# A change to a kernel

A Trainium2 kernel in raw Bass. Each change is traced through the code before it is run; then its result is given, and at the end why.

## The inputs

From the reference program:

~~~python
kernel_name = 'mk_seq_preln_d1_jaxref_r8_30298d'
_drawn_inputs = setup_inputs
def setup_inputs(seed: int=0):
    np.random.seed(seed)
    _w = jnp.asarray
    def _L0_attn_setup():
        import jax, jax.numpy as jnp
        import numpy as np
        D_MODEL = 128
        N_HEADS = 16
        D_HEAD = D_MODEL // N_HEADS
        B, L = (2, 256)
        key = jax.random.key(seed)
        ks = jax.random.split(key, 9)
        s = 1.0 / np.sqrt(D_MODEL)
        inp = {'x': jax.random.normal(ks[0], (B, L, D_MODEL), dtype=jnp.float32)}
        for i, name in enumerate(['wq', 'wk', 'wv', 'wo']):
            inp[name + '_w'] = jax.random.normal(ks[1 + 2 * i], (D_MODEL, D_MODEL), dtype=jnp.float32) * s
            inp[name + '_b'] = jax.random.normal(ks[2 + 2 * i], (D_MODEL,), dtype=jnp.float32) * 0.01
        return inp
    _L0_attn_in = _L0_attn_setup()
    def _L0_ffn_setup():
        import jax, jax.numpy as jnp
        import numpy as np
        NUM_EXPERTS = 8
        TOP_K = 2
        key = jax.random.key(seed)
        ks = jax.random.split(key, 6)
        B, S, D, H, E = (4, 128, 128, 256, NUM_EXPERTS)
        x = jax.random.normal(ks[0], (B, S, D), dtype=jnp.float32)
        Wg = jax.random.normal(ks[1], (D, E), dtype=jnp.float32) * 0.02
        W1 = jax.random.normal(ks[2], (E, D, H), dtype=jnp.float32) * 0.02
        b1 = jax.random.normal(ks[3], (E, H), dtype=jnp.float32) * 0.02
        W2 = jax.random.normal(ks[4], (E, H, D), dtype=jnp.float32) * 0.02
        b2 = jax.random.normal(ks[5], (E, D), dtype=jnp.float32) * 0.02
        return {'x': x, 'Wg': Wg, 'W1': W1, 'b1': b1, 'W2': W2, 'b2': b2}
    _L0_ffn_in = _L0_ffn_setup()
    _d = {'L0_attn_x': _L0_attn_in['x'], 'L0_attn_wq_w': _L0_attn_in['wq_w'], 'L0_attn_wq_b': _L0_attn_in['wq_b'], 'L0_attn_wk_w': _L0_attn_in['wk_w'], 'L0_attn_wk_b': _L0_attn_in['wk_b'], 'L0_attn_wv_w': _L0_attn_in['wv_w'], 'L0_attn_wv_b': _L0_attn_in['wv_b'], 'L0_attn_wo_w': _L0_attn_in['wo_w'], 'L0_attn_wo_b': _L0_attn_in['wo_b'], 'L0_ffn_Wg': _L0_ffn_in['Wg'], 'L0_ffn_W1': _L0_ffn_in['W1'], 'L0_ffn_b1': _L0_ffn_in['b1'], 'L0_ffn_W2': _L0_ffn_in['W2'], 'L0_ffn_b2': _L0_ffn_in['b2']}
    _x0 = _d['L0_attn_x']
    _d['L0_attn_x'] = jax.random.normal(jax.random.fold_in(jax.random.key(seed), 1), (8, 512, 128), dtype=_x0.dtype)
    del _x0
    return _d
def setup_inputs(seed=0):
    import zlib
    import numpy as np
    out = dict(_drawn_inputs(seed))
    spreads = {}
    factors = {'L0_attn_wq_b': 5.877,
     'L0_attn_wk_b': 8.0,
     'L0_attn_wv_b': 8.0,
     'L0_attn_wo_b': 200.0,
     'L0_ffn_Wg': 21.42,
     'L0_ffn_W1': 24.238,
     'L0_ffn_b1': 178.831,
     'L0_ffn_W2': 8.0,
     'L0_ffn_b2': 200.0}
    for name, (base, spread) in spreads.items():
        noise = np.random.default_rng([zlib.crc32(name.encode()), seed]).standard_normal(out[name].shape)
        drawn = base * np.exp(spread * noise) if base else spread * noise
        out[name] = jnp.asarray(drawn.astype(out[name].dtype))
    for name, factor in factors.items():
        out[name] = (out[name] * factor).astype(out[name].dtype)
    return out
~~~

## The kernel

This version passes the check below. Parts that the changes do not touch are left out, as marked.

~~~python
from contextlib import ExitStack
import concourse.bass as bass
from concourse import mybir
ALU = mybir.AluOpType
ACT = mybir.ActivationFunctionType
AX_X = mybir.AxisListType.X
F32 = mybir.dt.float32
BF16 = mybir.dt.bfloat16
I32 = mybir.dt.int32
U32 = mybir.dt.uint32
P = 128
HEADS = 16
DH = P // HEADS
EPS = 1e-5
def wait(eng, sem, value, most=None):
    if isinstance(value, int):
        value = value if most is None else min(value, most)
        if value <= 0:
            return
    eng.wait_ge(sem, value)
# ... lines 21 to 26 left out
def preln_linear_attention_moe(nc, x, w_qkv, b_qkvo, w_o, w_gate, w1, b1, w2, b2, out):
    B, L, D = x.shape
    E, _, H = w1.shape
    T = L // P
    N = B * T
    TOKENS = N * P
# ... lines 33 to 54 stand in the diff
    AHEAD = [range(0, T), range(T, 3 * T), range(3 * T, N)]
    assert D == P and T == 4 and H == HC * P
    with ExitStack() as ctx:
        def sb(name, shape, dt=F32):
            return ctx.enter_context(nc.sbuf_tensor(name, shape, dt))
# ... lines 60 to 76 stand in the diff
        bias_high = sb("bias_high", [P, 4 * D], BF16)
# ... lines 78 to 89 left out
        x_sb = sb("x_sb", [P, N * D])
# ... lines 91 to 97 left out
        back = sb("back", [P, N * K * D])
# ... lines 99 to 111 left out
        rows = sb("rows", [P, N, K, ROW])
# ... lines 113 to 118 left out
        top = sb("top", [P, T, E])
        top_i = sb("top_i", [P, T, E], U32)
        pick = sb("pick", [P, T, K, E])
# ... lines 122 to 147 stand in the diff
        hT = sb("hT", [P, W, HC, P])
        y_sb = sb("y_sb", [P, G, D])
        ps = ctx.enter_context(nc.psum_tensor("ps", [P, 8, 512], F32))
# ... lines 151 to 155 left out
        ps_T1 = ps[:, 6, 0:P]
        ps_qT = ps[:, 6, P:2 * P]
        ps_oT = ps[:, 6, 2 * P:3 * P]
# ... lines 159 to 166 stand in the diff
        ps_lg_last = ps[:, 1, 2 * D:2 * D + T * E].rearrange("p (t e) -> p t e", t=T)
# ... lines 168 to 175 stand in the diff
        eps_done, first_done = sem("eps_done"), sem("first_done")
        stats_raw, stats_done, log1_done, rstd_done, norm_done = sem("stats_raw"), sem("stats_done"), sem("log1_done"), sem("rstd_done"), sem("norm_done")
        xn_done, T1_done, xnT_done = sem("xn_done"), sem("T1_done"), sem("xnT_done")
        qkv_mm, qkv_done, qT_mm, qT_done = sem("qkv_mm"), sem("qkv_done"), sem("qT_mm"), sem("qT_done")
        outer_pool, outer_dve, run_done, kv_done, state_done = sem("outer_pool"), sem("outer_dve"), sem("run_done"), sem("kv_done"), sem("state_done")
        prod_done, o_done, oT_mm, oT_done = sem("prod_done"), sem("o_done"), sem("oT_mm"), sem("oT_done")
# ... lines 182 to 186 left out
        rows_done, T2_done, xn2T_done, lg_mm = sem("rows_done"), sem("T2_done"), sem("xn2T_done"), sem("lg_mm")
        gmax_done, shift_done, exp_done, gsum_done = sem("gmax_done"), sem("shift_done"), sem("exp_done"), sem("gsum_done")
        expert_done, grec_done, top_done, topi_done = sem("expert_done"), sem("grec_done"), sem("top_done"), sem("topi_done")
# ... lines 190 to 202 stand in the diff
        def tile(g):
# ... lines 204 to 213 stand in the diff
            return ap.rearrange("p (h a) -> p h a", h=HEADS)
        def bcast(ap):
# ... lines 216 to 224 stand in the diff
        def read(engine, numbers, most):
            return nc.values_load_multi_w_load_instructions(
                numbers, engines=[engine], min_val=0, max_val=most,
                skip_runtime_bounds_check_because="the table's steps bound them")[1]
        def block_step(stages, k):
            for lag, stage in stages:
                if 0 <= k - lag < BLOCKS:
# ... lines 232 to 239 stand in the diff
                return sp.dma_start(x_sb[:, b * T * D:(b + 1) * T * D].rearrange("p (t d) -> p t d", t=T), x_t[b])
            load_x(0).then_inc(x_in[0], 16)
            sp.dma_start(wqkv_sb[:, :], w_qkv).then_inc(w_qkv_in, 16)
# ... lines 243 to 247 left out
            sp.dma_start(w1_sb[:, :].rearrange("d (e h) -> d e h", e=E), w1.rearrange("e d h -> d e h")).then_inc(w_ffn, 16)
            sp.dma_start(b1_col[:, :], b1).then_inc(w_ffn, 16)
            for c in range(HC):
# ... lines 251 to 286 stand in the diff
            pool.wait_ge(fills, 1)
            pool.affine_select(out=ident[:, :], in_=ident[:, :], compare_op=ALU.not_equal, fill=1.0,
                               base=0, pattern=[[-1, P]], channel_multiplier=1).then_inc(ident_done, 1)
            pool.wait_ge(fills, N_FILLS)
            pool.affine_select(out=causal[:, :], in_=causal[:, :], compare_op=ALU.is_ge, fill=0.0,
                               base=0, pattern=[[1, P]], channel_multiplier=-1).then_inc(masks_done, 1)
            hm = heads(headmask[:, :])
            pool.affine_select(out=hm, in_=hm, compare_op=ALU.is_ge, fill=0.0,
                               base=0, pattern=[[-DH, HEADS], [0, DH]], channel_multiplier=1).then_inc(masks_done, 1)
            pool.affine_select(out=earlier[:, :], in_=earlier[:, :], compare_op=ALU.is_ge, fill=0.0,
                               base=-1, pattern=[[1, P]], channel_multiplier=-1).then_inc(consts, 1)
            pool.wait_ge(masks_done, 2)
            pool.affine_select(out=hm, in_=hm, compare_op=ALU.is_ge, fill=0.0,
# ... lines 300 to 311 stand in the diff
                wait(pool, qkv_done, g + 1)
                wait(pool, run_done, g + 1 - OUTER_RING)
                k = heads(qkv[:, g % QKV_RING, D:2 * D]).unsqueeze(2).to_broadcast([P, HEADS, DH, DH])
                v = heads(qkv[:, g % QKV_RING, 2 * D:3 * D]).unsqueeze(3).to_broadcast([P, HEADS, DH, DH])
# ... lines 316 to 327 stand in the diff
                wait(pool, chosen_done, g + 1)
# ... lines 329 to 333 left out
            def b2_split(g):
# ... lines 335 to 344 left out
                elif g == 9:
# ... lines 346 to 349 left out
                    pool.tensor_copy(b2_parts[32:33, :], b2_middle[32:33, :]).then_inc(b2_done, 1)
# ... lines 351 to 371 stand in the diff
            for part in range(3):
                act.dma_start(bias_bc[32 * part:32 * part + 1, :], b_qkvo.rearrange("(one n) -> one n", one=1)).then_inc(bias_in, 16)
# ... lines 374 to 399 left out
            def shift2_out(g):
                wait(act, rstd2_done, g + 1)
                act.activation(norm2[:, g, 1:2], mean2[:, g:g + 1], ACT.Identity, scale=norm2[:, g, 0:1]).then_inc(norm2_done, 1)
            def chosen(g):
# ... lines 404 to 413 stand in the diff
                wait(act, T1_done, g + 1 - RING)
                act.activation(xn[:, g % RING, :], tile(g), ACT.Identity, bias=norm[:, g, 1:2],
# ... lines 416 to 458 left out
            def xn2T_out(g):
                wait(act, T2_done, g + 1)
                wait(act, lg_mm, g + 1 - RING)
# ... lines 462 to 468 stand in the diff
            def xT_out(n):
# ... lines 470 to 521 left out
            xn2T_out(N - 2)
# ... lines 523 to 534 stand in the diff
            dve.memset(eps[:, :], EPS).then_inc(eps_done, 1)
            dve.memset(ident[:, :], 0.0).then_inc(fills, 1)
# ... lines 537 to 543 stand in the diff
            dve.memset(picked[:, 0, T, :], 0.0).then_inc(before_done, 1)
# ... lines 545 to 613 left out
            def softmax_end(g):
                if g % T < T - 1:
                    return
                b = g // T
                wait(dve, exp_done, b + 1)
                wait(dve, chosen_done, T * b)
                for u in range(T):
                    dve.max(top[:, u, :], expd[:, u, :]).then_inc(top_done, 1)
                dve.tensor_reduce(gsum[:, :], expd[:, :, :], AX_X, ALU.add).then_inc(gsum_done, 1)
                for u in range(T):
                    wait(dve, top_done, T * b + u + 1)
                    apart(dve)
                    dve.max_index(top_i[:, u, :], top[:, u, :], expd[:, u, :]).then_inc(topi_done, 1)
                wait(dve, topi_done, g + 1)
                wait(dve, expert_done, 1)
                if g + STATE_AFTER < N - 2:
                    wait(dve, kv_done, states(g + STATE_AFTER))
                numbers_e = ps_expert if g + STATE_AFTER < N - 2 else expert_no[:, :]
                dve.tensor_tensor(pick[:, :, :, :], top_i[:, :, 0:K].unsqueeze(3).to_broadcast([P, T, K, E]),
                                  numbers_e.unsqueeze(1).unsqueeze(1).to_broadcast([P, T, K, E]),
                                  ALU.is_equal).then_inc(pick_done, 1)
                wait(dve, gsum_done, b + 1)
                dve.reciprocal(grec[:, :], gsum[:, :]).then_inc(grec_done, 1)
                wait(dve, pick_done, b + 1)
                with nc.allow_low_precision("zero or one is exact in bfloat16"):
                    dve.tensor_reduce(picked[:, b, 0:T, :], pick[:, :, :, :].rearrange("p t k e -> p t e k"),
                                      AX_X, ALU.add).then_inc(picked_done, 1)
# ... lines 641 to 647 stand in the diff
                    return
# ... lines 649 to 669 left out
            mean1_out(2)
# ... lines 671 to 677 stand in the diff
                nonlocal steps
# ... lines 679 to 752 stand in the diff
            def w1_out(n):
                if n == 0:
                    dve.wait_ge(w_ffn, (2 + HC) * 16)
                wait(dve, h_mm, n + 1 - W)
# ... lines 757 to 764 stand in the diff
            for s in range(-2, N):
# ... lines 766 to 775 stand in the diff
# ... lines 776 to 779 left out
# ... lines 780 to 800 stand in the diff
# ... lines 801 to 873 left out
            def rank(g):
                if g % T < T - 1:
# ... lines 876 to 882 stand in the diff
                wait(pe, placeof_done, b)
                pe.matmul(ps_place, earlier[:, :], picked[:, b, 0:T, :], start=True, stop=False, skip_group_check=True)
                for u in range(T - 1):
# ... lines 886 to 894 stand in the diff
                    pe.matmul(ps[:, 2, 0:P], ident[:, :], ident[:, :], start=True, stop=True)
            pe.wait_ge(ident_done, 1)
            unread(9)
# ... lines 898 to 910 stand in the diff
# ... lines 911 to 989 left out
# ... lines 990 to 1001 stand in the diff
# ... lines 1002 to 1011 left out
            rank(N - T - 1)
# ... lines 1013 to 1022 stand in the diff
# ... lines 1023 to 1044 left out
~~~

## The check

Each version is built for the chip and then run in the instruction-level simulator with its race detector on. The run must end, and the outputs must be finite and agree with the reference within bounds. A version can fail by a data race, a semaphore race, a deadlock, NaN or inf, wrong values, a read of memory that it has not written, or a refusal by the build. The simulator fills memory that was never written with NaN and refuses most reads of bytes that still belong to an earlier tile.

## Change 1, to the kernel above

~~~diff
--- before.py
+++ after.py
@@ -33,22 +33,22 @@
     HC = H // P
     OUTER = D * DH
     K = 2
-    ROW = D + 2
-    REGION = TOKENS + P
+    ROW = D + 1
+    EARLY = 5
+    OFFSET = EARLY * L + 2 * P
+    REGION = TOKENS + 4 * P
     PAD_BLOCK = E * REGION
-    NOWHERE = K * TOKENS
     G = 16
     W = 4
     READ = 8
     STATE_AFTER = 7
-    BLOCKS = (K * TOKENS + E * (P - 1)) // P
-    EARLY = 5
-    FIRST = (K * EARLY * L - E * (P - 1)) // P
-    FIRST -= FIRST % READ
-    REST = BLOCKS - FIRST
-    GROUPS = (B - 2, B - 1, B)
-    QE = len(GROUPS) * E
-    CLOSING = [(b * T, T) for b in range(B - 1)] + [((B - 1) * T + u, T // 2) for u in range(0, T, T // 2)]
+    FIRST = (K * EARLY * L + E * (P - 1)) // P + 1
+    REST = (K * (B - EARLY) * L + E * (P - 1)) // P
+    BLOCKS = FIRST + REST
+    SIZE = (FIRST, REST)
+    QE = (EARLY * E, (B - EARLY) * E)
+    BEHIND = 10
+    CLOSING = [(b * T, T) for b in range(B - 1)] + [((B - 1) * T, T // 2), (N - 2, 1), (N - 1, 1)]
     RING = 4
     OUTER_RING = 4
     QKV_RING = 3 * T
@@ -60,17 +60,19 @@
         def sem(name):
             return ctx.enter_context(nc.semaphore(name))
         dispatched = nc.dram_tensor("dispatched", [PAD_BLOCK + P, ROW], F32, kind="Internal").ap()
-        returned = nc.dram_tensor("returned", [K * TOKENS, D], F32, kind="Internal").ap()
+        results = nc.dram_tensor("results", [PAD_BLOCK + P, D], F32, kind="Internal").ap()
         ident = sb("ident", [P, P])
         causal = sb("causal", [P, P])
         earlier = sb("earlier", [P, P], BF16)
         ones = sb("ones", [P, P], BF16)
         headmask = sb("headmask", [P, P])
         expert_no = sb("expert_no", [P, E])
-        region_of = sb("region_of", [1, QE])
-        region_h = sb("region_h", [P, E], BF16)
-        block_no = sb("block_no", [1, BLOCKS])
-        block_row = sb("block_row", [1, BLOCKS])
+        region_of = [sb(f"region_of{i}", [P, m]) for i, m in enumerate(QE)]
+        region_h = sb("region_h", [P, 2, E], BF16)
+        block_no = sb("block_no", [P, 1])
+        block_row = sb("block_row", [P, 1])
+        expert_step = sb("expert_step", [P, QE[0]])
+        one_row = sb("one_row", [P, QE[0]])
         padding = sb("padding", [P, ROW])
         wqkv_sb = sb("wqkv_sb", [P, 3 * D])
         bias_bc = sb("bias_bc", [P, 4 * D])
@@ -122,26 +124,22 @@
         picked = sb("picked", [P, B + 1, T + 1, E], BF16)
         place_of = sb("place_of", [P, T, K, E])
         slot = sb("slot", [P, N * K], I32)
-        cnt_i = sb("cnt_i", [1, QE], I32)
-        expert_step = sb("expert_step", [1, QE])
-        end_row = sb("end_row", [1, E], I32)
-        one_row = sb("one_row", [1, QE])
-        n_full = sb("n_full", [1, E])
-        end_full = sb("end_full", [1, E])
-        end_first = sb("end_first", [1, E + 1])
-        taken = sb("taken", [1, QE + E])
-        n_rest = sb("n_rest", [1, QE])
-        end_rest = sb("end_rest", [1, QE])
-        start_row = sb("start_row", [1, QE + 1])
-        jump = [sb(f"jump{i}", [1, m]) for i, m in enumerate((E, QE))]
-        past = [sb("past0", [1, FIRST, E])[:, :, :], bias_bc[0:1, 0:REST * QE // 2].bitcast(BF16).rearrange("p (m e) -> p m e", m=REST)]
-        skipped = [sb("skipped0", [1, FIRST, E])[:, :, :], sb("skipped1", [1, REST, QE])[:, :, :]]
-        row_f = [sb(f"row_f{i}", [1, m]) for i, m in enumerate((FIRST, REST))]
-        expert_f = [sb(f"expert_f{i}", [1, m]) for i, m in enumerate((FIRST, REST))]
-        row_at = [sb(f"row_at{i}", [1, m], I32) for i, m in enumerate((FIRST, REST))]
-        w1_at = [sb(f"w1_at{i}", [1, m], I32) for i, m in enumerate((FIRST, REST))]
-        b1_at = [sb(f"b1_at{i}", [1, m], I32) for i, m in enumerate((FIRST, REST))]
-        w2_at = [sb(f"w2_at{i}", [1, m], I32) for i, m in enumerate((FIRST, REST))]
+        end_row = sb("end_row", [1, 2, E], I32)
+        cnt_i = [sb(f"cnt_i{i}", [P, m], I32) for i, m in enumerate(QE)]
+        taken = [sb(f"taken{i}", [P, E + m]) for i, m in enumerate(QE)]
+        n_of = [sb(f"n_of{i}", [P, m]) for i, m in enumerate(QE)]
+        end_of = [sb(f"end_of{i}", [P, m]) for i, m in enumerate(QE)]
+        start_row = [sb(f"start_row{i}", [P, m + 1]) for i, m in enumerate(QE)]
+        jump = [sb(f"jump{i}", [P, m]) for i, m in enumerate(QE)]
+        steps_past = [sb(f"steps_past{i}", [P, m]) for i, m in enumerate(QE)]
+        rows_past = [sb(f"rows_past{i}", [P, m]) for i, m in enumerate(QE)]
+        expert_f = [sb(f"expert_f{i}", [P, 1]) for i in range(2)]
+        row_sum = [sb(f"row_sum{i}", [P, 1]) for i in range(2)]
+        row_f = [sb(f"row_f{i}", [P, 1]) for i in range(2)]
+        row_at = [sb(f"row_at{i}", [1, m], I32) for i, m in enumerate(SIZE)]
+        w1_at = [sb(f"w1_at{i}", [1, m], I32) for i, m in enumerate(SIZE)]
+        b1_at = [sb(f"b1_at{i}", [1, m], I32) for i, m in enumerate(SIZE)]
+        w2_at = [sb(f"w2_at{i}", [1, m], I32) for i, m in enumerate(SIZE)]
         xt = sb("xt", [P, G, ROW])
         xT = sb("xT", [P, W, P])
         w1_of = sb("w1_of", [P, W, H])
@@ -159,8 +157,8 @@
         ps_T2 = ps[:, 6, 3 * P:4 * P]
         ps_att = ps[:, 7, 0:P]
         ps_place = ps[:, 7, P:P + T * E].rearrange("p (t e) -> p t e", t=T)
-        ps_cnt = ps[0:1, 1, D + E:D + 2 * E]
-        ps_cnts = ps[0:1, 1, D + E:D + E + QE]
+        ps_cnt = [ps[:, 1, D + E:D + E + m] for m in QE]
+        ps_table = [ps[0:1, 6 + i, 0:2 * m].rearrange("p (two m) -> p two m", two=2) for i, m in enumerate(SIZE)]
         ps_qT_last = [ps[:, 0, 0:P], ps[:, 0, P:2 * P]]
         ps_att_last = [ps[:, 7, 0:P], ps[:, 5, 0:P], ps[:, 4, 0:P], ps[:, 5, 0:P]]
         ps_T2_last = [ps[:, 2, 0:P], ps[:, 3, 0:P]]
@@ -168,8 +166,8 @@
         ps_x = [ps[:, 2, 0:P], ps[:, 0, 0:P]]
         ps_h = [ps[:, 3 + u, 0:H] for u in range(2)]
         ps_y = [ps[:, 5 + u, 0:D] for u in range(2)]
-        passed, fills, ident_done, masks_done, ids_done, consts = (
-            sem("passed"), sem("fills"), sem("ident_done"), sem("masks_done"), sem("ids_done"), sem("consts"))
+        passed, fills, ident_done, masks_done, consts = (
+            sem("passed"), sem("fills"), sem("ident_done"), sem("masks_done"), sem("consts"))
         x_in = [sem(f"x_in{b}") for b in range(B)]
         w_qkv_in, w_o_in, w_g_in, w_ffn = sem("w_qkv_in"), sem("w_o_in"), sem("w_g_in"), sem("w_ffn")
         bias_in, bias_step, bias_done = sem("bias_in"), sem("bias_step"), sem("bias_done")
@@ -190,13 +188,15 @@
         chosen_done, pick_done, picked_done, before_done, place_mm = (
             sem("chosen_done"), sem("pick_done"), sem("picked_done"), sem("before_done"), sem("place_mm"))
         placeof_done, slot_done, dispatch_first, dispatch_rest = sem("placeof_done"), sem("slot_done"), sem("dispatch_first"), sem("dispatch_rest")
+        zeros_done, zeroed = sem("zeros_done"), sem("zeroed")
+        found_done, table_mm = sem("found_done"), sem("table_mm")
         cnt_mm, cnt_read, table_step, end_row_done, pads_done = sem("cnt_mm"), sem("cnt_read"), sem("table_step"), sem("end_row_done"), sem("pads_done")
         table_done = [sem("first_table_done"), sem("rest_table_done")]
         b2_in, b2_step, b2_done = sem("b2_in"), sem("b2_step"), sem("b2_done")
         xt_in = [sem(f"xt_in{t}") for t in range(G)]
         TX_done, xT_done, w1_done, h_mm, hT_done, y_mm, y_done = (
             sem("TX_done"), sem("xT_done"), sem("w1_done"), sem("h_mm"), sem("hT_done"), sem("y_mm"), sem("y_done"))
-        return_done = [sem(f"return_done{t}") for t in range(G)]
+        results_in = [sem(f"results_in{b}") for b in range(B)]
         back_in = [sem(f"back_in{u}") for u in range(len(CLOSING))]
         first_added, both_added = sem("first_added"), sem("both_added")
         stored = sem("stored")
@@ -204,10 +204,13 @@
             return x_sb[:, g * P:(g + 1) * P]
         def states(g):
             return (T - 1) * (g // T) + g % T if g >= 0 else 0
-        def returns(t, n):
-            return (n - t - 1) // G + 1 if n > t else 0
         def blocks_until(b):
-            return min((K * (b + 1) * L + E * (P - 1)) // P, BLOCKS)
+            first = b < EARLY
+            return (0 if first else FIRST) + (K * (b + 1 - (0 if first else EARLY)) * L + E * (P - 1)) // P
+        def batch_of(n):
+            return next(b for b in range(B) if b == B - 1 or n < blocks_until(b))
+        def blocks_of(b):
+            return sum(1 for n in range(BLOCKS) if batch_of(n) == b)
         def batches(g):
             return (g + 1) // T if g >= 0 else 0
         def heads(ap):
@@ -216,9 +219,10 @@
             return ap.partition_broadcast(P)
         x_t = x.rearrange("b (t p) d -> b p t d", p=P)
         out_t = out.rearrange("b (t p) d -> b p t d", p=P)
-        back_t = returned.rearrange("(b t p k) d -> b p t (k d)", b=B, t=T, k=K)
         N_FILLS = 6
-        N_CONSTS = 8
+        ZEROED = 16 * (PAD_BLOCK // (G * P) + 1)
+        ADDED_AT = (48, 58, 68, 78)
+        N_CONSTS = 14
         block = ctx.enter_context(nc.Block())
         def apart(eng):
             eng.sem_inc(passed, 1)
@@ -232,8 +236,9 @@
                     stage(k - lag)
         def numbers(table, n):
             part, at = (0, n) if n < FIRST else (1, n - FIRST)
-            last = min(at + READ, (FIRST, REST)[part])
-            return part, table[part][0:1, at:last]
+            return part, table[part][0:1, at:min(at + READ, SIZE[part])]
+        def reads(n):
+            return (n if n < FIRST else n - FIRST) % READ == 0
         @block.sync
         def _(sp):
             def load_x(b):
@@ -251,36 +256,47 @@
                 sp.dma_start(w2_sb[:, c, :].rearrange("p (e d) -> p e d", e=E),
                              w2[:, c * P:(c + 1) * P, :].rearrange("e p d -> p e d")).then_inc(w_ffn, 16)
             sp.dma_start(b2_bc[:, :], bcast(b2)).then_inc(b2_in, 16)
-            sp.wait_ge(consts, N_CONSTS)
             sp.wait_ge(fills, N_FILLS)
             sp.dma_start(dispatched[PAD_BLOCK:PAD_BLOCK + P, :], padding[:, :]).then_inc(pads_done, 16)
+            sp.wait_ge(zeros_done, 1)
+            for first in range(0, PAD_BLOCK, G * P):
+                sp.dma_start(results[first:first + G * P, :].rearrange("(p j) d -> p j d", j=G), y_sb[:, :, :]).then_inc(zeroed, 16)
+            sp.dma_start(results[PAD_BLOCK:PAD_BLOCK + P, :], y_sb[:, 0, :]).then_inc(zeroed, 16)
             row_of = {}
+            result_row = {}
+            def pad_ends(i):
+                sp.wait_ge(end_row_done, i + 1)
+                for row in read(mybir.EngineType.SP, end_row[0:1, i, 0:E], PAD_BLOCK):
+                    sp.dma_start(dispatched[bass.ds(row, P), :], padding[:, :]).then_inc(pads_done, 16)
             def load_block(n):
-                if n == FIRST:
-                    sp.wait_ge(end_row_done, 1)
-                    for row in read(mybir.EngineType.SP, end_row[0:1, 0:E], PAD_BLOCK):
-                        sp.dma_start(dispatched[bass.ds(row, P), :], padding[:, :]).then_inc(pads_done, 16)
-                if n % READ == 0:
+                if n == FIRST - 12:
+                    pad_ends(1)
+                if reads(n):
                     part, at = numbers(row_at, n)
                     sp.wait_ge(table_done[part], 4)
                     row_of.update(enumerate(read(mybir.EngineType.SP, at, PAD_BLOCK), n))
                 if n == 0:
+                    sp.wait_ge(pads_done, 16 * (E + 1))
                     sp.wait_ge(dispatch_first, 16 * K * T * EARLY)
                 if n == FIRST:
-                    sp.wait_ge(pads_done, 16 * (E + 1))
+                    sp.wait_ge(pads_done, 16 * (2 * E + 1))
                     sp.wait_ge(dispatch_rest, 16 * K * (N - T * EARLY))
-                wait(sp, return_done[n % G], 16 * (n // G))
+                wait(sp, y_done, n + 1 - G)
                 sp.dma_start(xt[:, n % G, :], dispatched[bass.ds(row_of[n], P), :]).then_inc(xt_in[n % G], 16)
-            for n in range(BLOCKS):
-                load_block(n)
-            for u, (g, tiles) in enumerate(CLOSING):
-                b = g // T
-                if b + 1 in GROUPS or b == 0:
-                    if g % T == 0:
-                        for t in range(G):
-                            sp.wait_ge(return_done[t], 16 * returns(t, blocks_until(max(b, GROUPS[0] - 1))))
-                sp.dma_start(back[:, g * K * D:(g + tiles) * K * D].rearrange("p (t f) -> p t f", t=tiles),
-                             back_t[b][:, g % T:g % T + tiles, :]).then_inc(back_in[u], 16)
+            def store_block(n):
+                if reads(n):
+                    part, at = numbers(row_at, n)
+                    result_row.update(enumerate(read(mybir.EngineType.SP, at, PAD_BLOCK), n))
+                if n == 0:
+                    sp.wait_ge(zeroed, ZEROED)
+                sp.wait_ge(y_done, n + 1)
+                sp.dma_start(results[bass.ds(result_row[n], P), :], y_sb[:, n % G, :]).then_inc(results_in[batch_of(n)], 16)
+            pad_ends(0)
+            for n in range(BLOCKS + BEHIND):
+                if n < BLOCKS:
+                    load_block(n)
+                if n >= BEHIND:
+                    store_block(n - BEHIND)
             sp.wait_ge(stored, 16 * len(CLOSING))
         @block.gpsimd
         def _(pool):
@@ -300,12 +316,12 @@
                                base=DH - 1, pattern=[[DH, HEADS], [0, DH]], channel_multiplier=-1).then_inc(masks_done, 1)
             pool.iota(expert_no[:, :], pattern=[[1, E]], base=0, channel_multiplier=0,
                       allow_small_or_imprecise_dtypes=True).then_inc(consts, 1)
-            pool.iota(region_of[:, :], pattern=[[0, len(GROUPS)], [REGION, E]], base=0, channel_multiplier=0,
+            for i in range(2):
+                pool.iota(region_of[i][:, :], pattern=[[0, QE[i] // E], [REGION, E]], base=i * OFFSET, channel_multiplier=0,
+                          allow_small_or_imprecise_dtypes=True).then_inc(consts, 1)
+            pool.iota(region_h[0:1, :, :], pattern=[[OFFSET, 2], [REGION, E]], base=0, channel_multiplier=0,
                       allow_small_or_imprecise_dtypes=True).then_inc(consts, 1)
-            pool.iota(region_h[0:1, :], pattern=[[REGION, E]], base=0, channel_multiplier=0,
-                      allow_small_or_imprecise_dtypes=True).then_inc(consts, 1)
-            pool.iota(rows[:, :, :, D:ROW].bitcast(I32), pattern=[[P * K, N], [1, K], [0, ROW - D]], base=0,
-                      channel_multiplier=K).then_inc(ids_done, 1)
+            pool.memset(y_sb[:, :, :], 0.0).then_inc(zeros_done, 1)
             def outer_product(g):
                 if g % 2:
                     return
@@ -316,12 +332,17 @@
                 pool.tensor_tensor(outer[:, g % OUTER_RING, :].rearrange("p (h b a) -> p h b a", h=HEADS, b=DH), k, v,
                                    ALU.mult).then_inc(outer_pool, 1)
                 if g == 0:
-                    pool.iota(padding[:, D:ROW].bitcast(I32), pattern=[[0, ROW - D]], base=NOWHERE, channel_multiplier=0).then_inc(consts, 1)
-                    pool.iota(block_no[:, :], pattern=[[1, BLOCKS]], base=0, channel_multiplier=0,
+                    pool.iota(block_no[:, :], pattern=[[0, 1]], base=0, channel_multiplier=1,
                               allow_small_or_imprecise_dtypes=True).then_inc(consts, 1)
-                    pool.iota(block_row[:, :], pattern=[[P, BLOCKS]], base=0, channel_multiplier=0,
+                    pool.iota(block_row[:, :], pattern=[[0, 1]], base=0, channel_multiplier=P,
                               allow_small_or_imprecise_dtypes=True).then_inc(consts, 1)
                     pool.memset(one_row[:, :], 1.0).then_inc(consts, 1)
+                    pool.memset(expert_step[:, :], 1.0).then_inc(consts, 1)
+                    pool.wait_ge(consts, 9)
+                    pool.memset(expert_step[:, :].rearrange("p (q e) -> p q e", e=E)[:, :, E - 1], float(1 - E)).then_inc(consts, 1)
+                    for i in range(2):
+                        pool.memset(taken[i][:, 0:E], 0.0).then_inc(consts, 1)
+                        pool.memset(start_row[i][:, QE[i]:QE[i] + 1], float(PAD_BLOCK)).then_inc(consts, 1)
             def dispatch(g):
                 wait(pool, slot_done, batches(g - g % T + T - 1))
                 wait(pool, rows_done, g + 1)
@@ -351,21 +372,23 @@
                     pool.wait_ge(b2_done, 2)
                     pool.tensor_tensor(b2_parts[64:65, :], b2_bc[64:65, :], b2_middle[64:65, :], ALU.subtract).then_inc(b2_done, 1)
                     pool.wait_ge(b2_done, 3)
-            def send_back(n):
-                wait(pool, y_done, n + 1)
+            def gather(g):
+                if g % T == 0:
+                    pool.wait_ge(results_in[g // T], 16 * blocks_of(g // T))
+                unit = next(u for u, (first, tiles) in enumerate(CLOSING) if first <= g < first + tiles)
                 apart(pool)
-                pool.indirect_dma_start(
-                    out=returned[:, :], out_offset=bass.IndirectOffsetOnAxis(ap=xt[:, n % G, D:D + 1].bitcast(I32), axis=0),
-                    in_=y_sb[:, n % G, :], in_offset=None,
-                    bounds_check=K * TOKENS - 1, oob_is_err=False).then_inc(return_done[n % G], 16)
+                for k in range(K):
+                    pool.indirect_dma_start(
+                        out=back[:, (g * K + k) * D:(g * K + k + 1) * D], out_offset=None, in_=results[:, :],
+                        in_offset=bass.IndirectOffsetOnAxis(ap=slot[:, g * K + k:g * K + k + 1], axis=0)).then_inc(back_in[unit], 16)
             for s in range(N + 16):
                 if s >= 16:
                     dispatch(s - 16)
                 if s < N:
                     outer_product(s)
                     b2_split(s)
-            for n in range(BLOCKS):
-                send_back(n)
+            for g in range(N):
+                gather(g)
         @block.scalar
         def _(act):
             act.wait_ge(bias_step, 1)
@@ -404,10 +427,9 @@
                 if g % T < T - 1:
                     return
                 b = g // T
-                wait(act, ids_done, 1)
                 wait(act, grec_done, b + 1)
                 for u in range(T):
-                    act.activation(rows[:, g + 1 - T + u, :, D + 1], top[:, u, 0:K], ACT.Identity,
+                    act.activation(rows[:, g + 1 - T + u, :, D], top[:, u, 0:K], ACT.Identity,
                                    scale=grec[:, u:u + 1]).then_inc(chosen_done, 1)
             def normalize(g):
                 wait(act, norm_done, 1 + (g >= AHEAD[1].start) + (g >= AHEAD[2].start))
@@ -462,7 +484,7 @@
                 act.activation(xn2T[:, g % RING, :], ps_T2 if g < N - 7 else ps_T2_last[g % 2], ACT.Identity).then_inc(xn2T_done, 1)
             bias_at = {}
             def bias_registers(n):
-                if n % READ == 0:
+                if reads(n):
                     part, at = numbers(b1_at, n)
                     act.wait_ge(table_done[part], 3)
                     bias_at.update(enumerate(read(mybir.EngineType.Activation, at, (E - 1) * HC), n))
@@ -523,12 +545,17 @@
             xn2T_out(N - 1)
             exponentials(N - 1)
             chosen(N - 1)
-            for k in range(-3, BLOCKS + 3):
-                block_step(block_stages, k)
-            for u, (g, tiles) in enumerate(CLOSING):
+            def store(u):
+                g, tiles = CLOSING[u]
                 act.wait_ge(both_added, u + 1)
                 act.dma_start(out_t[g // T][:, g % T:g % T + tiles, :],
                               x_sb[:, g * D:(g + tiles) * D].rearrange("p (t d) -> p t d", t=tiles)).then_inc(stored, 16)
+            for k in range(-3, BLOCKS + 3):
+                block_step(block_stages, k)
+                if k in ADDED_AT:
+                    store(ADDED_AT.index(k) - 1) if ADDED_AT.index(k) else None
+            for u in range(len(ADDED_AT) - 1, len(CLOSING)):
+                store(u)
         @block.vector
         def _(dve):
             dve.memset(bias_bc[:, :], 0.0).then_inc(bias_step, 1)
@@ -537,7 +564,7 @@
             dve.memset(causal[:, :], 1.0).then_inc(fills, 1)
             dve.memset(headmask[:, :], 1.0).then_inc(fills, 1)
             dve.memset(earlier[:, :], 1.0).then_inc(fills, 1)
-            dve.memset(region_h[:, :], 0.0).then_inc(fills, 1)
+            dve.memset(region_h[:, :, :], 0.0).then_inc(fills, 1)
             dve.memset(padding[:, :], 0.0).then_inc(fills, 1)
             dve.memset(ones[:, :], 1.0).then_inc(bias_done, 1)
             dve.memset(bias_parts[:, :], 0.0).then_inc(bias_step, 1)
@@ -641,7 +668,7 @@
                 wait(dve, picked_done, b + 1)
                 wait(dve, before_done, b + 1)
                 with nc.allow_low_precision("whole numbers up to 64 are exact in bfloat16"):
-                    dve.tensor_reduce(picked[:, b + 1, T, :], picked[:, b, :, :].rearrange("p t e -> p e t"),
+                    dve.tensor_reduce(picked[:, b + 1, T, :], picked[:, b, 0:T + (b != EARLY), :].rearrange("p t e -> p e t"),
                                       AX_X, ALU.add).then_inc(before_done, 1)
             def places(g):
                 if g % T < T - 1:
@@ -671,7 +698,7 @@
             scale1_out(1)
             mean1_out(3)
             dve.wait_ge(masks_done, 3)
-            dve.wait_ge(consts, 4)
+            dve.wait_ge(consts, 5)
             dve.tensor_copy(ps_expert, expert_no[:, :]).then_inc(expert_done, 1)
             steps = 0
             def step(ins):
@@ -679,74 +706,64 @@
                 steps += 1
                 ins.then_inc(table_step, 1)
                 dve.wait_ge(table_step, steps)
-            def experts_of(i):
-                dve.tensor_scalar(w1_at[i][:, :], expert_f[i][:, :], float(E - 1), float(H), ALU.min, ALU.mult).then_inc(table_done[i], 1)
-                dve.tensor_scalar(b1_at[i][:, :], expert_f[i][:, :], float(E - 1), float(HC), ALU.min, ALU.mult).then_inc(table_done[i], 1)
-                dve.tensor_scalar(w2_at[i][:, :], expert_f[i][:, :], float(E - 1), float(D), ALU.min, ALU.mult).then_inc(table_done[i], 1)
-            def count_first():
-                dve.wait_ge(cnt_mm, 1)
-                dve.tensor_copy(cnt_i[:, 0:E], ps_cnt).then_inc(cnt_read, 1)
-            def first_table():
+            def counts(i):
+                dve.wait_ge(cnt_mm, i + 1)
                 dve.wait_ge(consts, N_CONSTS)
-                dve.wait_ge(cnt_read, 1)
-                step(dve.tensor_scalar(cnt_i[:, 0:E], cnt_i[:, 0:E], P.bit_length() - 1, None, ALU.arith_shift_right))
-                step(dve.tensor_copy(n_full[:, :], cnt_i[:, 0:E]))
-                step(dve.tensor_tensor_scan(end_full[:, :], one_row[:, 0:E], n_full[:, :], 0.0, ALU.mult, ALU.add))
-                step(dve.tensor_scalar(jump[0][:, :], n_full[:, :], -float(P), float(REGION), ALU.mult, ALU.add))
-                step(dve.tensor_tensor(past[0], block_no[:, 0:FIRST].unsqueeze(2).to_broadcast([1, FIRST, E]),
-                                       end_full[:, :].unsqueeze(1).to_broadcast([1, FIRST, E]), ALU.is_ge))
-                step(dve.tensor_reduce(expert_f[0][:, :], past[0], AX_X, ALU.add))
-                experts_of(0)
-                step(dve.tensor_tensor(skipped[0], past[0], jump[0][:, :].unsqueeze(1).to_broadcast([1, FIRST, E]), ALU.mult))
-                step(dve.tensor_reduce(row_f[0][:, :], skipped[0], AX_X, ALU.add))
-                step(dve.tensor_tensor(row_f[0][:, :], row_f[0][:, :], block_row[:, 0:FIRST], ALU.add))
-                dve.tensor_scalar(row_at[0][:, :], row_f[0][:, :], float(PAD_BLOCK), None, ALU.min).then_inc(table_done[0], 1)
-            def left_by_first():
-                step(dve.memset(end_first[:, 0:1], 0.0))
-                step(dve.tensor_scalar(end_first[:, 1:E + 1], end_full[:, :], float(FIRST), None, ALU.min))
-                step(dve.tensor_tensor(taken[:, 0:E], end_first[:, 1:E + 1], end_first[:, 0:E], ALU.subtract))
-                step(dve.memset(expert_step[:, :], 1.0))
-                for q in range(1, len(GROUPS)):
-                    step(dve.memset(expert_step[:, q * E - 1:q * E], float(1 - E)))
-                step(dve.memset(start_row[:, QE:QE + 1], float(PAD_BLOCK)))
-            def rest_ends():
-                dve.wait_ge(cnt_mm, 2)
-                dve.tensor_tensor(end_row[:, :], ps_cnts[:, QE - E:QE], region_of[0:1, 0:E], ALU.add).then_inc(end_row_done, 1)
-                step(dve.tensor_scalar(cnt_i[:, :], ps_cnts, float(P - 1), None, ALU.add))
-                step(dve.tensor_scalar(cnt_i[:, :], cnt_i[:, :], P.bit_length() - 1, None, ALU.arith_shift_right))
-                step(dve.tensor_copy(taken[:, E:QE + E], cnt_i[:, :]))
-                step(dve.tensor_tensor(n_rest[:, :], taken[:, E:QE + E], taken[:, 0:QE], ALU.subtract))
-                step(dve.tensor_tensor_scan(end_rest[:, :], one_row[:, :], n_rest[:, :], 0.0, ALU.mult, ALU.add))
+                dve.tensor_tensor(end_row[:, i, :], ps_cnt[i][0:1, QE[i] - E:QE[i]], region_of[i][0:1, 0:E], ALU.add).then_inc(end_row_done, 1)
+                dve.tensor_scalar(cnt_i[i][:, :], ps_cnt[i], float(P - 1), None, ALU.add).then_inc(cnt_read, 1)
+            def blocks_of_groups(i):
+                dve.wait_ge(cnt_read, i + 1)
+                step(dve.tensor_scalar(cnt_i[i][:, :], cnt_i[i][:, :], P.bit_length() - 1, None, ALU.arith_shift_right))
+                step(dve.tensor_copy(taken[i][:, E:E + QE[i]], cnt_i[i][:, :]))
+            def ends(i):
+                step(dve.tensor_tensor(n_of[i][:, :], taken[i][:, E:E + QE[i]], taken[i][:, 0:QE[i]], ALU.subtract))
+                step(dve.tensor_tensor_scan(end_of[i][:, :], one_row[:, 0:QE[i]], n_of[i][:, :], 0.0, ALU.mult, ALU.add))
+            def jumps(i):
+                step(dve.scalar_tensor_tensor(out=start_row[i][:, 0:QE[i]], in0=taken[i][:, 0:QE[i]], scalar=float(P), in1=region_of[i][:, :],
+                                              op0=ALU.mult, op1=ALU.add))
+                step(dve.tensor_tensor(jump[i][:, :], start_row[i][:, 1:QE[i] + 1], start_row[i][:, 0:QE[i]], ALU.subtract))
+                step(dve.scalar_tensor_tensor(out=jump[i][:, :], in0=n_of[i][:, :], scalar=-float(P), in1=jump[i][:, :],
+                                              op0=ALU.mult, op1=ALU.add))
+            def experts_found(i):
+                step(dve.scalar_tensor_tensor(out=steps_past[i][:, :], in0=end_of[i][:, :], scalar=block_no[:, 0:1], in1=expert_step[:, 0:QE[i]],
+                                              op0=ALU.is_le, op1=ALU.mult))
+                dve.tensor_reduce(expert_f[i][:, :], steps_past[i][:, :], AX_X, ALU.add).then_inc(found_done, 1)
+            def rows_found(i):
+                step(dve.scalar_tensor_tensor(out=rows_past[i][:, :], in0=end_of[i][:, :], scalar=block_no[:, 0:1], in1=jump[i][:, :],
+                                              op0=ALU.is_le, op1=ALU.mult))
+                step(dve.tensor_reduce(row_sum[i][:, :], rows_past[i][:, :], AX_X, ALU.add))
+                dve.scalar_tensor_tensor(out=row_f[i][:, :], in0=row_sum[i][:, :], scalar=start_row[i][:, 0:1], in1=block_row[:, :],
+                                         op0=ALU.add, op1=ALU.add).then_inc(found_done, 1)
+            def table(i):
+                dve.wait_ge(table_mm, i + 1)
+                dve.tensor_scalar(w1_at[i][:, :], ps_table[i][:, 0, :], float(E - 1), float(H), ALU.min, ALU.mult).then_inc(table_done[i], 1)
+                dve.tensor_scalar(b1_at[i][:, :], ps_table[i][:, 0, :], float(E - 1), float(HC), ALU.min, ALU.mult).then_inc(table_done[i], 1)
+                dve.tensor_scalar(w2_at[i][:, :], ps_table[i][:, 0, :], float(E - 1), float(D), ALU.min, ALU.mult).then_inc(table_done[i], 1)
+                dve.tensor_scalar(row_at[i][:, :], ps_table[i][:, 1, :], float(PAD_BLOCK), None, ALU.min).then_inc(table_done[i], 1)
+            def first_found():
+                blocks_of_groups(0)
+                ends(0)
+                jumps(0)
+                experts_found(0)
+                rows_found(0)
             def rest_table(k):
                 if k == 3:
-                    rest_ends()
+                    counts(1)
+                elif k == 4:
+                    blocks_of_groups(1)
                 elif k == 5:
-                    with nc.allow_low_precision("zero or one is exact in bfloat16"):
-                        step(dve.tensor_tensor(past[1], block_no[:, 0:REST].unsqueeze(2).to_broadcast([1, REST, QE]),
-                                               end_rest[:, :].unsqueeze(1).to_broadcast([1, REST, QE]), ALU.is_ge))
+                    ends(1)
+                elif k == 6:
+                    jumps(1)
                 elif k == 7:
-                    step(dve.tensor_tensor(skipped[1], past[1], expert_step[:, :].unsqueeze(1).to_broadcast([1, REST, QE]), ALU.mult))
-                elif k == 9:
-                    step(dve.tensor_reduce(expert_f[1][:, :], skipped[1], AX_X, ALU.add))
-                elif k == 10:
-                    experts_of(1)
-                elif k == 11:
-                    step(dve.scalar_tensor_tensor(out=start_row[:, 0:QE], in0=taken[:, 0:QE], scalar=float(P), in1=region_of[:, :],
-                                                  op0=ALU.mult, op1=ALU.add))
-                    step(dve.tensor_tensor(jump[1][:, :], start_row[:, 1:QE + 1], start_row[:, 0:QE], ALU.subtract))
-                    step(dve.scalar_tensor_tensor(out=jump[1][:, :], in0=n_rest[:, :], scalar=-float(P), in1=jump[1][:, :],
-                                                  op0=ALU.mult, op1=ALU.add))
-                elif k == 13:
-                    step(dve.tensor_tensor(skipped[1], past[1], jump[1][:, :].unsqueeze(1).to_broadcast([1, REST, QE]), ALU.mult))
-                elif k == 15:
-                    step(dve.tensor_reduce(row_f[1][:, :], skipped[1], AX_X, ALU.add))
-                elif k == 17:
-                    step(dve.scalar_tensor_tensor(out=row_f[1][:, :], in0=row_f[1][:, :], scalar=start_row[:, 0:1],
-                                                  in1=block_row[:, 0:REST], op0=ALU.add, op1=ALU.add))
-                    dve.tensor_scalar(row_at[1][:, :], row_f[1][:, :], float(PAD_BLOCK), None, ALU.min).then_inc(table_done[1], 1)
+                    experts_found(1)
+                elif k == 8:
+                    rows_found(1)
+                elif k == 14:
+                    table(1)
             w1_from = {}
             def registers(n):
-                if n % READ == 0:
+                if reads(n):
                     part, at = numbers(w1_at, n)
                     dve.wait_ge(table_done[part], 3)
                     w1_from.update(enumerate(read(mybir.EngineType.DVE, at, (E - 1) * H), n))
@@ -757,8 +774,11 @@
                 dve.tensor_copy(w1_of[:, n % W, :], w1_sb[:, bass.ds(w1_from[n], H)]).then_inc(w1_done, 1)
             def y_weighted(n):
                 wait(dve, y_mm, n + 1)
-                wait(dve, return_done[n % G], 16 * (n // G))
-                dve.tensor_scalar(y_sb[:, n % G, :], ps_y[n % 2], xt[:, n % G, D + 1:D + 2], None, ALU.mult).then_inc(y_done, 1)
+                if n == 0:
+                    dve.wait_ge(zeroed, ZEROED)
+                if n >= G:
+                    dve.wait_ge(results_in[batch_of(n - G)], 16 * blocks_of(batch_of(n - G)))
+                dve.tensor_scalar(y_sb[:, n % G, :], ps_y[n % 2], xt[:, n % G, D:D + 1], None, ALU.mult).then_inc(y_done, 1)
             block_stages = [(5, y_weighted), (0, w1_out), (-3, registers)]
             tile_stages = [(5, add_residual), (9, softmax_end), (1, attend_sum), (8, softmax_start), (0, attend), (0, scales_ahead),
                            (9, places), (2, state_out), (-2, outer_product), (-2, statistics_ahead)]
@@ -766,10 +786,10 @@
                 for lag, stage in tile_stages:
                     if 0 <= s - lag < N:
                         stage(s - lag)
-            softmax_end(N - 2 * T - 1)
-            count_first()
+            counts(0)
             state_out(N - 2)
             add_residual(N - 5)
+            softmax_end(N - 2 * T - 1)
             attend_sum(N - 1)
             state_out(N - 1)
             places(N - 2 * T - 1)
@@ -780,21 +800,26 @@
             softmax_start(N - T - 1)
             softmax_end(N - T - 1)
             places(N - T - 1)
-            first_table()
-            left_by_first()
+            first_found()
             softmax_start(N - 1)
             softmax_end(N - 1)
+            table(0)
             places(N - 1)
+            def closing(u):
+                g, tiles = CLOSING[u]
+                x2_u = x_sb[:, g * D:(g + tiles) * D].rearrange("p (t d) -> p t d", t=tiles)
+                y_u = back[:, g * K * D:(g + tiles) * K * D].rearrange("p (t k d) -> p t k d", t=tiles, k=K)
+                dve.wait_ge(back_in[u], 16 * K * tiles)
+                dve.tensor_tensor(x2_u, x2_u, y_u[:, :, 0, :], ALU.add).then_inc(first_added, 1)
+                dve.wait_ge(first_added, u + 1)
+                dve.tensor_tensor(x2_u, x2_u, y_u[:, :, 1, :], ALU.add).then_inc(both_added, 1)
             for k in range(-3, BLOCKS + 5):
                 block_step(block_stages, k)
                 rest_table(k)
-            for u, (g, tiles) in enumerate(CLOSING):
-                x2_u = x_sb[:, g * D:(g + tiles) * D].rearrange("p (t d) -> p t d", t=tiles)
-                y_u = back[:, g * K * D:(g + tiles) * K * D].rearrange("p (t k d) -> p t k d", t=tiles, k=K)
-                dve.wait_ge(back_in[u], 16)
-                dve.tensor_tensor(x2_u, x2_u, y_u[:, :, 0, :], ALU.add).then_inc(first_added, 1)
-                dve.wait_ge(first_added, u + 1)
-                dve.tensor_tensor(x2_u, x2_u, y_u[:, :, 1, :], ALU.add).then_inc(both_added, 1)
+                if k in ADDED_AT:
+                    closing(ADDED_AT.index(k))
+            for u in range(len(ADDED_AT), len(CLOSING)):
+                closing(u)
         @block.tensor
         def _(pe):
             def transpose1(g):
@@ -876,7 +901,7 @@
                     return
                 b = g // T
                 if b == 0:
-                    pe.wait_ge(consts, 4)
+                    pe.wait_ge(consts, 5)
                 wait(pe, picked_done, b + 1)
                 wait(pe, before_done, b + 1)
                 wait(pe, x2_done, g + 5, N - T + 1)
@@ -886,9 +911,10 @@
                     pe.matmul(ps_place[:, u + 1:T, :], ones[:, :],
                               picked[:, b, u, :].unsqueeze(1).to_broadcast([P, T - 1 - u, E]),
                               start=False, stop=False, skip_group_check=True)
-                pe.matmul(ps_place, ones[:, :], picked[:, b, T, :].unsqueeze(1).to_broadcast([P, T, E]),
-                          start=False, stop=False, skip_group_check=True)
-                pe.matmul(ps_place, ones[:, :], region_h[:, :].unsqueeze(1).to_broadcast([P, T, E]),
+                if b != EARLY:
+                    pe.matmul(ps_place, ones[:, :], picked[:, b, T, :].unsqueeze(1).to_broadcast([P, T, E]),
+                              start=False, stop=False, skip_group_check=True)
+                pe.matmul(ps_place, ones[:, :], region_h[:, b // EARLY, :].unsqueeze(1).to_broadcast([P, T, E]),
                           start=False, stop=True, skip_group_check=True).then_inc(place_mm, 1)
             def unread(n):
                 for _ in range(n):
@@ -898,13 +924,20 @@
             def count_first():
                 pe.wait_ge(before_done, EARLY + 1)
                 pe.wait_ge(state_done, states(N - 3) - 1)
-                pe.matmul(ps_cnt, ones[:, 0:1], picked[:, EARLY, T, :], start=True, stop=True).then_inc(cnt_mm, 1)
+                pe.matmul(ps_cnt[0], ones[:, :], picked[:, 1:EARLY + 1, T, :], start=True, stop=True).then_inc(cnt_mm, 1)
             def count_groups():
                 pe.wait_ge(before_done, B + 1)
-                pe.matmul(ps_cnts, ones[:, 0:1], picked[:, GROUPS[0]:B + 1, T, :], start=True, stop=True).then_inc(cnt_mm, 1)
+                pe.matmul(ps_cnt[1], ones[:, :], picked[:, EARLY + 1:B + 1, T, :], start=True, stop=True).then_inc(cnt_mm, 1)
+            def in_a_row(i):
+                if i == 0:
+                    pe.wait_ge(oT_done, N)
+                pe.wait_ge(found_done, 2 * i + 1)
+                pe.matmul(ps_table[i][:, 0, :], expert_f[i][:, :], ident[:, 0:SIZE[i]], start=True, stop=True)
+                pe.wait_ge(found_done, 2 * i + 2)
+                pe.matmul(ps_table[i][:, 1, :], row_f[i][:, :], ident[:, 0:SIZE[i]], start=True, stop=True).then_inc(table_mm, 1)
             w2_from = {}
             def registers(n):
-                if n % READ == 0:
+                if reads(n):
                     part, at = numbers(w2_at, n)
                     pe.wait_ge(table_done[part], 3)
                     w2_from.update(enumerate(read(mybir.EngineType.PE, at, (E - 1) * D), n))
@@ -990,12 +1023,12 @@
             last_state(N - 2)
             last_project_out(N - 4)
             last_o_transposed(N - 3)
-            rank(N - 2 * T - 1)
             last_state(N - 1)
             last_project_out(N - 3)
             last_transpose2(N - 7)
             last_gate(N - 8)
             last_o_transposed(N - 2)
+            rank(N - 2 * T - 1)
             last_project_out(N - 2)
             last_transpose2(N - 6)
             last_o_transposed(N - 1)
@@ -1013,10 +1046,13 @@
             last_transpose2(N - 1)
             last_gate(N - 2)
             last_gate(N - 1)
+            in_a_row(0)
             rank(N - 1)
             count_groups()
             for k in range(-3, BLOCKS + 4):
                 block_step(block_stages, k)
+                if k == 12:
+                    in_a_row(1)
 _OUT = (8, 512, 128)
 def kernel(L0_attn_x, L0_attn_wq_w, L0_attn_wq_b, L0_attn_wk_w, L0_attn_wk_b, L0_attn_wv_w, L0_attn_wv_b,
            L0_attn_wo_w, L0_attn_wo_b, L0_ffn_Wg, L0_ffn_W1, L0_ffn_b1, L0_ffn_W2, L0_ffn_b2):
~~~

### Trace

**Step 1. The hunks, in order.**
- Constants: ROW=129, OFFSET=2816, REGION=4608, PAD_BLOCK=36864, FIRST=6136//128+1=48, REST=31, BLOCKS=79, QE=(40,24), 10 CLOSING units.
- DRAM `results` [36992,128] replaces `returned`; table inputs move to 128 partitions.
- Table buffers per part; `past` and `skipped` go.
- `ps_cnt`: bank 1, columns 136:176, all partitions. `ps_table`: bank 6 0:96, bank 7 0:62.
- Semaphores: `ids_done`, `return_done` go; `zeros_done`, `zeroed`, `found_done`, `table_mm`, `results_in[b]` come.
- `blocks_until`, `batch_of`, `blocks_of`, `reads`; ZEROED=304, N_CONSTS=14.
- SP: zeroes `results`, pads twice, stores blocks 10 behind the loads.
- Pool: new iotas and memsets; `gather` replaces `send_back`.
- ACT: weight in column D; stores inside the block loop.
- DVE: count restarts at batch 5, new tables, new `y_weighted` waits, closings inside the loop, `softmax_end(23)` moved.
- PE: `rank` per part, wider counts, `in_a_row`, `rank(23)` moved.

**Step 2. Counts.** `consts`: earlier 1, expert_no 2, region_of 3 and 4, region_h 5, block_no 6, block_row 7, one_row 8, expert_step 9 and 10, taken and start_row 11 to 14. The waits on 5, 9 and 14 agree. `zeroed`: 36864/2048=18 DMAs plus one, 19·16=304. The removed SP wait on `consts` guarded the padding iota, which is gone; `padding` is now written only by the sixth `fills` memset, and SP still waits for N_FILLS=6.

**Step 3. Places.** Are the `region_h` values exact in bf16? They are 256·18e and 256·(18e+11), with factors at most 137, so exact. For b=5 the reduce takes `0:4` and `rank` skips the carry, so the second part counts from 0. An expert holds at most 2560 first-part rows; its pad ends by 2688 < 2816. The second part ends by 2816+1536+128=4480 < 4608. Pads begin after the last dispatched row of their part, so pad and dispatch rows are disjoint.

**Step 4. Batches of blocks.** `blocks_until` = 15, 23, 31, 39, 47, 63, 71, 79, so `blocks_of` = 15, 8, 8, 8, 8, 16, 8, 8, and block 47 falls in batch 5. Every wait on `results_in[b]` and `back_in[u]` asks for the full count, so no partial sum can meet it. `pads_done` ≥144 is waited at n=0, before `pad_ends(1)` at n=36 issues more.

**Step 5. Is there a cycle?** `y_weighted(16)` needs stores 0 to 14; store 14 follows load 24, which needs `y_done` ≥9. The tightest trip is `y_weighted(63)`: batch 5, stores 47 to 62. Store 62 needs `y_done` ≥63, given by `y_weighted(62)`, and follows load 72, which needs 57. Both are met. `pad_ends(1)` needs `counts(1)` at DVE k=3. PE `in_a_row(1)` at k=12 needs `found_done` 4 from DVE k=8; `table(1)` follows at k=14, long before block 48. `in_a_row(0)` precedes `rank(31)` and `table(0)` precedes `places(31)`, in matching order. `rank(23)` waits `x2_done` 28, and `add_residual(27)` now stands before `softmax_end(23)`. `closing(0)` at k=48 and `closing(3)` at k=78 need blocks below 15 and 39. The printed waits form no cycle.

**Step 6. SBUF reuse.** Pool zeroes `y_sb`, SP waits `zeros_done`, and DVE's first write waits `zeroed` ≥304. Slot n%16 is rewritten after the whole batch of n−16 is stored. `xt` slot n%16 is reloaded after `y_done` ≥ n−15, the last reader of block n−16.

**Step 7. PSUM.** Bank 6 is written by `in_a_row(0)` after `oT_done` ≥32. PE waits only `table_done[0]` ≥3, while the fourth read (`row_at`) is also from bank 6. Can `ps_y[1]` collide with it? Block 1 needs `xt`, and SP loads only after `sp.wait_ge(table_done[part], 4)`, which closes it. Bank 7 is written after `found_done` ≥3, raised by DVE after `places(31)`. The second `start=True` clears bits, not data, as the Trainium skill's "PSUM — Partial Sum Buffer" states, and nothing accumulates there. The other users of bank 1 and their waits are left out.

**Step 8. Table values.** Partition n computes `row_f` = `start_row[0]` + the jumps of groups with `end_of` ≤ n + 128n. The jumps telescope. Let M be the number of real blocks, the sum of ceil(count/128) over experts. For n ≥ M every group is past and the row is 36864+128(n−M), clamped by `ALU.min` to 36864. All table operands are fp32 or int32 in SBUF from partition 0, each written before its `step`.

**Step 9. Stores of spare blocks.** The first part has 5120 rows, so M = 40 plus the rounding of eight experts, about 44 and at most 47. With 48 blocks, blocks M to 47 all carry row 36864. In the second part M is about 28 of 31, so blocks near 76 to 78 do too. The old `send_back` dropped these rows through `bounds_check` with `oob_is_err=False`. Now each runs

`sp.dma_start(results[bass.ds(result_row[n], P), :], y_sb[:, n % G, :])`

onto rows 36864:36992. What orders store 45 after store 44? SP waits only `y_done` ≥46. `y_weighted(45)` waited for `results_in[batch_of(29)]`, batch 1, blocks 15 to 22. `y_weighted(47)` waited for batch 2, blocks up to 30. No wait covers the completion of store 44 before stores 45 to 47 are issued. The Trainium skill's "DMA: Bandwidth & Descriptors" states that a later descriptor may finish its write before an earlier one, and that a shared queue does not replace a wait on the completion semaphore. Only M=47 would leave a single spare block, and that needs nearly every expert one row over a block edge. So several unordered writes reach the same DRAM bytes. The values are zeros, since the pad weight is 0, and no slot points there; the outputs are untouched, but the writes are unordered.

**Step 10. Gathers.** `gather` for batch b reads rows in blocks of groups up to b, all below `blocks_until(b)`; Pool has waited for each earlier batch in turn. Later stores go to other blocks, so the rows read are disjoint from rows in flight. The source pattern names all of `results`, and how the detector counts that the Trainium skill does not say. `dispatch` and the writer of `rows[..., 0:D]` are left out.

**Step 11. Space.** The removed `skipped1` held 39·24·4=3744 bytes; the new tables take about 2.5 KiB. The total does not grow. SP now keeps two sets of eight row registers; the limit is not given.

**Step 12. Weighing.** Counts, cycles, PSUM and values close on printed lines. The one open fault is the write-after-write race of step 9 on `results[36864:36992]`, present on every schedule for any likely routing, first met near stores 44 to 47. A pass would need the detector to let equal writes from one queue go. A register refusal at build is less likely. The forecast is a data race in DRAM.

Verdict before the run: it fails with a data race (chance of passing: 33 in 100).

### Result

The version failed with a data race.

~~~text
RaceCondition: Single-core race (core 0)
WRITE(results) without proper synchronization with prior op WRITE(results) that updates results_in4 to 96, but this WRITE only waited on results_in4 >= 0. Both are SDMA packets (numbered per (queue, engine) ring, over the whole run, in the order their producers registered them): prior is packets on HWDGE queue of SP (qSPDynamicHW) engines 0,1,2,3,4,5,6,7,8,9,10,11,12,13,14,15 (#151 on engine 0); current is packets on HWDGE queue of SP (qSPDynamicHW) engines 0,1,2,3,4,5,6,7,8,9,10,11,12,13,14,15 (#153 on engine 0): same ring (engine 0), but no packet from #151 up to (not including) #153 carries [cut]
Prior Instruction I-1022 :  SP DMACopy out=[dt.float32@results_set:R[SP_tmp_1020][[128, 128], [1, 128]], R64[SP_bcreg1_lo:SP_bcreg1_hi]] in=[dt.float32@y_sb_set+1536:[[2048, 128], [1, 128]], R64[SP_bcreg1_lo:SP_bcreg1_hi]] queue=qSPDynamicHW mode=Copy oob_is_err=True cce_op=AluOpType.bypass single_packet=False ant_dge_precooked=True  update:S[results_in4]+=16
Current Instruction I-1034 :  SP DMACopy out=[dt.float32@results_set:R[SP_tmp_1032][[128, 128], [1, 128]], R64[SP_bcreg1_lo:SP_bcreg1_hi]] in=[dt.float32@y_sb_set+1664:[[2048, 128], [1, 128]], R64[SP_bcreg1_lo:SP_bcreg1_hi]] queue=qSPDynamicHW mode=Copy oob_is_err=True cce_op=AluOpType.bypass single_packet=False ant_dge_precooked=True  update:S[results_in4]+=16
~~~

## Trying a fix

Step 9 found this. The message's `y_sb` offsets 1536 and 1664 are slots 12 and 13, stores 44 and 45; `results_in4` at 96 counts blocks 39 to 44. Each store that can follow a spare one must first wait for its predecessor's completion; the waits touch only those blocks.

~~~diff
--- before.py
+++ after.py
@@ -291,4 +291,8 @@
                     sp.wait_ge(zeroed, ZEROED)
                 sp.wait_ge(y_done, n + 1)
+                first = n < FIRST
+                if n - (0 if first else FIRST) > K * (EARLY if first else B - EARLY) * L // P:
+                    b = batch_of(n - 1)
+                    sp.wait_ge(results_in[b], 16 * sum(1 for m in range(n) if batch_of(m) == b))
                 sp.dma_start(results[bass.ds(result_row[n], P), :], y_sb[:, n % G, :]).then_inc(results_in[batch_of(n)], 16)
             pad_ends(0)
~~~

At least 40 and 24 blocks are real, so waits before stores 41 to 47 and 73 to 78 order every pair of spare writes inside a part; store 45 waits for 96. Each count covers all stores issued so far on that semaphore, so none is partial. The full wait before `y_weighted(63)` separates the parts. The waits need only earlier stores, so no cycle. What remains is the unreached tail: gathers, closings and second-part rows. Chance of passing: 77 in 100.

The patched version passed the check.

The run confirms that waiting for the preceding store removes the race and brings no deadlock; the patched version was not run on a chip. It proves neither other routings nor that each wait is needed. The patch cures the fault: the spare writes are now ordered. It gives up the overlap of stores 40 to 47 and 72 to 78, including real blocks among them, and holds SP's later loads behind those waits. Separate spare rows in `results` would also keep the writes apart.

## Why change 1 failed

The deciding rule comes from the Trainium skill's "DMA: Bandwidth & Descriptors": two DMAs on one queue are not ordered in their writes without a completion wait. The kernel before the change had a like clamp, but it fed only loads, and `send_back` dropped pad rows through `bounds_check` with `oob_is_err=False`. Only the checker objects (chip not run): the spare writes carry rows weighted by zero, and no `slot` points there.

The trace in hindsight. Step 9 decided it. Two of its batch numbers are false. "`batch_of(29)`, batch 1, blocks 15 to 22" should be batch 2, blocks 23 to 30. "`y_weighted(47)` waited for batch 2, blocks up to 30" should be batch 3, blocks 31 to 38. Neither wait covers store 44, so the finding stands. Its "nearly every expert one row over a block edge" is also too strict: M=47 needs all eight experts to end past a block edge by 128 rows together, 16 each on average. Step 8's "All table operands are fp32 or int32 in SBUF" is too wide, because `counts` and `table` read `ps_cnt` and `ps_table` in PSUM; the failure did not turn on it.

The result settles step 12: the detector does not excuse equal writes from one queue, and the build accepted the registers of step 11. The patched version keeps `gather` unchanged, which settles the open question of step 10 for the simulator. Steps 7 and 10 rested partly on left-out lines, so step 12's "Counts, cycles, PSUM and values close on printed lines" is too wide for PSUM: the other users of bank 1 are not printed. The estimate of M in step 9 was a guess.

To carry over. When a row table clamped to one spare block starts to address DMA stores as well as loads, count how many entries reach the clamp. Check that each such store has its own rows or is issued only after the earlier store's completion, for example through its own wait on that semaphore or through a chain of waits that contains one.
